# Perceiver block: cross-attention, self-attention and quantised feed-forward layers, two layers

A Trainium2 kernel in Tile, and a series of changes to it. Each change is traced through the code, then its result is given.

The kernel keeps the activations `x` in SBUF as 16 tiles of 128 tokens and runs a cross-attention, a self-attention and a feed-forward part in each of two layers. Layer 0 is a software pipeline over `jobs`: iteration `t` projects one job while earlier jobs pass through scores, softmax, weighted sums and output, and `dequantize` prepares the feed-forward weights a step at a time. TensorE writes projections and transposes to PSUM banks handed out by tag, ScalarE and VectorE read them back, and GpSimd does normalisation helpers and bias rows. Inside `tc.manual_schedule` the four compute engines run in the order of the code, while DMAs from `nc.sync` stay free. Tile derives the waits from tile accesses and gives each tag its `bufs` slots.

## The inputs

The reference program's inputs, by name, type and shape:

~~~text
x: float32 [64, 32, 256]
ctx_1024: float32 [64, 257, 256]
L0_xattn_Wq: float32 [256, 256]
L0_xattn_bq: float32 [256]
L0_xattn_Wk: float32 [256, 256]
L0_xattn_bk: float32 [256]
L0_xattn_Wv: float32 [256, 256]
L0_xattn_bv: float32 [256]
L0_xattn_Wo: float32 [256, 256]
L0_xattn_bo: float32 [256]
L0_attn_Wqkv: float32 [256, 768]
L0_attn_bqkv: float32 [768]
L0_attn_Wout: float32 [256, 256]
L0_attn_bout: float32 [256]
L0_attn_Wgate: float32 [256, 256]
L0_attn_bgate: float32 [256]
L0_attn_pos_bias: float32 [40, 16]
L0_ffn_w_gate: float32 [768, 256]
L0_ffn_w_up: float32 [768, 256]
L0_ffn_w_down: float32 [256, 768]
L1_xattn_Wq: float32 [256, 256]
L1_xattn_bq: float32 [256]
L1_xattn_Wk: float32 [256, 256]
L1_xattn_bk: float32 [256]
L1_xattn_Wv: float32 [256, 256]
L1_xattn_bv: float32 [256]
L1_xattn_Wo: float32 [256, 256]
L1_xattn_bo: float32 [256]
L1_attn_Wqkv: float32 [256, 768]
L1_attn_bqkv: float32 [768]
L1_attn_W1p: float32 [256, 64]
L1_attn_W2p: float32 [256, 64]
L1_attn_plucker_scale: float32 [16]
L1_attn_Wout: float32 [256, 256]
L1_attn_bout: float32 [256]
L1_ffn_w1_w: float32 [1024, 256]
L1_ffn_w1_s: float32 [1024]
L1_ffn_w2_w: float32 [1024, 256]
L1_ffn_w2_s: float32 [1024]
L1_ffn_h1_w: float32 [1024, 1024]
L1_ffn_h1_s: float32 [1024]
L1_ffn_h2_w: float32 [1024, 1024]
L1_ffn_h2_s: float32 [1024]
L1_ffn_w3_w: float32 [256, 1024]
L1_ffn_w3_s: float32 [256]
~~~

## The kernel

This version passes the check below. Parts that the changes do not touch are left out, as marked.

~~~python
from contextlib import ExitStack
from itertools import cycle
import numpy as np
import concourse.bass as bass
import concourse.tile as tile
from concourse import bass_isa, mybir
from concourse._compat import with_exitstack
from concourse.masks import make_identity
F32 = mybir.dt.float32
F32R = mybir.dt.float32r
I32 = mybir.dt.int32
I16 = mybir.dt.int16
AF = mybir.ActivationFunctionType
ALU = mybir.AluOpType
AX = mybir.AxisListType
PSUM = bass.MemoryType.PSUM
B, L, D, S = 64, 32, 256, 257
H, HD = 16, 16
NT = B * L
P = 128
NTILE = NT // P
NST = NTILE // 4
ST = 4 * P
SK = S - 1
F0 = 768
F1 = 1024
NEG = -1.0e30
MAGIC = 12582912.0
QMAX = 32767.0
EPS = 1e-5
_COLS = {}
# ... lines 32 to 39 left out
NCOL = _n
_ROWS = {n: i for i, n in enumerate(
    ("x0_bv", "x0_bo", "a0_bv", "a0_bo", "x1_bv", "x1_bo", "a1_bv", "a1_bo", "w3_s"))}
NROW = len(_ROWS)
F1_W = (("f1_w1", 2, F1), ("f1_w2", 2, F1), ("f1_h1", 8, F1), ("f1_h2", 8, F1), ("f1_w3", 8, D))
M_H8, M_H16, M_CAUSAL, M_BATCH, M_J = 0, 8, 24, 56, 60
NMASK = M_J + 96
def bc(ap, axis, n):
    a = ap.unsqueeze(axis)
    shape = list(a.shape)
    shape[axis] = n
    return a.to_broadcast(shape)
@with_exitstack
def tile_perceiver(ctx: ExitStack, tc: tile.TileContext, d: dict, out: bass.AP):
    nc = tc.nc
    const = ctx.enter_context(tc.tile_pool(name="const", bufs=1))
    small = ctx.enter_context(tc.tile_pool(name="small", bufs=3))
    ps = {}
    def psum_plan(stack, **bufs):
        ps.clear()
        for tag, n in bufs.items():
            ps[tag] = stack.enter_context(
                tc.tile_pool(name=f"ps_{tag}", bufs=n, space=PSUM, reuse_waits="tile")
            )
    def bank(tag):
        tag = tag if tag in ps else "mm"
        return ps[tag].tile([P, 512], F32, tag=tag, name=tag)
    hand_order = {nc.tensor.engine, nc.vector.engine, nc.scalar.engine, nc.gpsimd.engine}
    def mm_bank(i):
        return bank("mm") if i % 2 == 0 or "sc" not in ps else bank("sc")
    x = const.tile([P, NTILE, D], F32, tag="x", name="x")
    x_view = d["x"].rearrange("(t p) e -> p t e", p=P)
    def load_x(n):
        nc.sync.dma_start(x[:, 2 * n : 2 * n + 2, :], x_view[:, 2 * n : 2 * n + 2, :])
    load_x(0)
    cols = const.tile([P, NCOL], F32, tag="cols", name="cols")
    nc.scalar.dma_start(cols, d["cols"])
    masks = const.tile([P, NMASK], F32, tag="masks", name="masks")
    nc.scalar.dma_start(masks, d["masks"])
    upto_f1 = ExitStack()
    rowp = upto_f1.enter_context(tc.tile_pool(name="rowp", bufs=1))
    rows = rowp.tile([P, NROW, D], F32, tag="rows", name="rows")
    def load_rows(queue, a, b):
        queue.dma_start(
            rows[:, a:b].rearrange("p r e -> p (r e)"), d["rows"][a * D : b * D].partition_broadcast(P)
        )
    load_rows(nc.scalar, 0, 2)
    ident = const.tile([P, P], F32, tag="ident", name="ident")
    make_identity(nc, ident)
    eps = const.tile([P, 1], F32, tag="eps", name="eps")
    nc.gpsimd.memset(eps, EPS)
    mhalf = const.tile([P, 1], F32, tag="mhalf", name="mhalf")
    nc.gpsimd.memset(mhalf, -0.5)
    magic = const.tile([P, 1], F32, tag="magic", name="magic")
    nc.gpsimd.memset(magic, MAGIC)
    def col(name, i=0):
        a = _COLS[name][0] + i
        return cols[:, a : a + 1]
    def row(name):
        return rows[:, _ROWS[name], :]
    h8 = masks[:, M_H8 : M_H8 + 8]
# ... lines 101 to 105 left out
    h4 = const.tile([P, 4], F32, tag="h4", name="h4")
    nc.vector.tensor_tensor(h4, h8[:, 0:4], h8[:, 4:8], ALU.add)
    bias_of_head = {}
    for _b in ("x0_bk", "a0_bk", "a1_bk"):
        bh = const.tile([P, 2, 4], F32, tag=f"bh_{_b}", name=f"bh_{_b}")
# ... lines 111 to 113 left out
    x1_bvT = const.tile([P, 2], F32, tag="x1_bvT", name="x1_bvT")
    half_bg = const.tile([P, 2], F32, tag="half_bg", name="half_bg")
    a = _COLS["a0_bg"][0]
    nc.vector.tensor_scalar(half_bg, cols[:, a : a + 2], 0.5, None, ALU.mult)
    def load_w(pool, name, n, kt=2):
        w = pool.tile([P, kt, n], F32, tag=name, name=name)
        nc.sync.dma_start(w, d[name].rearrange("(k p) n -> p k n", p=P))
        return w
    def ln_stats(t0, n, tag):
        st6 = small.tile([P, n, 6], F32, tag=f"st6{tag}", name="st6", bufs=1)
        mv = small.tile([P, n, 2], F32, tag=f"mv{tag}", name="mv", bufs=2)
# ... lines 125 to 127 left out
        rstd = small.tile([P, n], F32, tag=f"rstd{tag}", name="rstd", bufs=2)
        nc.gpsimd.tensor_tensor(rstd, mv[:, :, 1], eps.to_broadcast([P, n]), ALU.add)
        nc.gpsimd.tensor_tensor(rstd, rstd, mhalf.to_broadcast([P, n]), ALU.pow)
        return mv, rstd
    def ln_transposed(pool, t0, stats, i0, dst):
        mv, rstd = stats
        xns = []
        for i in range(4):
            xn = pool.tile([P, D], F32, tag="xn", name="xn", bufs=3)
# ... lines 137 to 155 left out
    def proj_qk(pool, w, c0, src, bias, tag):
        o = pool.tile([P, 2, ST], F32, tag=tag, name=tag, bufs=2)
        for m in range(2):
            pm = proj_T(w, c0 + m * P, src, m)
            nc.scalar.activation(o[:, m, :], pm, AF.Identity, bias=col(bias, m))
        return o
    def row2(pool, name):
        r2 = pool.tile([P, 2, D], F32, tag=f"r_{name}", name="row2", bufs=1)
        nc.gpsimd.tensor_copy(r2, bc(row(name), 1, 2))
        return r2
    def proj_v(w, c0, src, r2, vz):
        pm = bank("mm")
        for i in range(2):
# ... lines 169 to 181 left out
    def pair_scores(qT, kb, extra=None, mask=None):
        if "sc2" in ps:
            sc = ps["sc2"].tile([P, 2, 512], F32, tag="sc2", name="sc2")
        else:
            sc = ps["s4"].tile([P, 4, 512], F32, tag="s4", name="s4")[:, 0:2]
# ... lines 187 to 222 left out
    def pair_masked(pool, sc, mask, bufs=2):
        sm = pool.tile([P, 32, L], F32, tag="sm", name="sm", bufs=bufs)
        nc.vector.tensor_tensor(
            sm, sc.rearrange("p r (x s) -> p (r x) s", s=L), mask, ALU.add
        )
        return sm
    def pair_max(sm):
        mx = small.tile([P, 32], F32, tag="mx", name="mx")
        nc.vector.tensor_reduce(mx, sm, AX.X, ALU.max)
        return mx
    def pair_less(sm, mx, out=None):
        out = sm if out is None else out
        nc.vector.tensor_tensor(out, sm, bc(mx, 2, L), ALU.subtract)
    def pair_rec(pe):
        sums = small.tile([P, 32], F32, tag="sums", name="sums")
        nc.vector.tensor_reduce(sums, pe, AX.X, ALU.add)
        rec = small.tile([P, 32], F32, tag="rec2", name="rec2")
        nc.vector.reciprocal(rec, sums)
        return rec
    def pair_times(pe, rec):
        nc.vector.tensor_tensor(pe, pe, bc(rec, 2, L), ALU.mult)
        return pe
    def pair_turn(pool, pe):
        pt = pool.tile([P, 32, L], F32, tag="pt", name="pt", bufs=1)
        nc.vector.transpose(
            pt.rearrange("p x l -> p (x l)"), pe.rearrange("p x l -> p (x l)")
        )
        return pt
    def by_column(on_dve, dst, src, scale):
        if on_dve:
            nc.vector.tensor_scalar(dst, src, scale, None, ALU.mult)
        else:
            nc.scalar.activation(dst, src, AF.Copy, scale=scale)
    def pair_sums(pool, pb, vz, gate=None, tag="o"):
# ... lines 257 to 270 left out
        oT = pool.tile([P, 2, 2, P], F32, tag="oT2", name="oT2", bufs=2)
# ... lines 272 to 294 left out
    def absmax(dst, src):
        nc.vector.tensor_reduce(dst, src, AX.X, ALU.max, apply_absolute_value=True)
    def normalized(pool, n, stats):
        mv, rstd = stats
        xns = []
        for i in range(2):
            xn = pool.tile([P, D], F32, tag="xn", name="xn", bufs=4)
# ... lines 302 to 306 left out
        return xns
    def transposed(xns, dst, mx=None):
        pt = bank("mm")
        for k in range(2):
# ... lines 311 to 316 left out
        if mx is not None:
            absmax(mx, pt)
    def norm_T(pool, n, dst, mx=None):
        transposed(normalized(pool, n, ln_stats(2 * n, 2, "pr")), dst, mx)
    def proj2(w, c0, src):
# ... lines 322 to 330 left out
    def queries2(pool, w, c0, src, bias):
        return queries_from(pool, proj2(w, c0, src), bias)
    def queries_from(pool, pm, bias):
        q = pool.tile([P, 2, 2 * P], F32, tag="qT", name="qT", bufs=2)
        for m in range(2):
            nc.scalar.activation(q[:, m, :], pm[:, m], AF.Identity, bias=col(bias, m))
        return q
    def add_row2(n, name):
        xs = x[:, 2 * n : 2 * n + 2, :]
        nc.gpsimd.tensor_tensor(xs, xs, bc(row(name), 1, 2), ALU.add)
    j_lines = const.tile([P, P], F32, tag="j_lines", name="j_lines")
    own_head = const.tile([P, 8], F32, tag="own_head", name="own_head")
    def lines_matrices(pool):
        last = pool.tile([96, 6], F32, tag="last6", name="last6")
        nc.vector.tensor_reduce(
            last, jmat.rearrange("p (h c) -> p c h", c=6), AX.X, ALU.add, apply_absolute_value=True
        )
        place = pool.tile([96, 6], F32, tag="place", name="place")
        for c in range(6):
            nc.vector.tensor_copy(place[:, c : c + 1], last[:, 5 - c : 6 - c])
        to = pool.tile([96, 2, 2, 4, 8], F32, tag="to", name="to")
        nc.gpsimd.memset(to, 0.0)
        hh = h16.rearrange("p (m r h) -> p m r h", m=2, r=2)
        for r in range(2):
            for m in range(2):
                nc.vector.tensor_tensor(
                    to[:, r, m, :, 0:6], bc(hh[:, m, r], 2, 6), bc(place, 1, 4), ALU.mult
                )
        to = to.rearrange("p r m h c -> p (r m h c)")
        among = pool.tile([96, 2, 4], F32, tag="among", name="among")
        nc.vector.tensor_tensor(among, hh[:, :, 0], hh[:, :, 1], ALU.add)
        js = pool.tile([96, 96], F32, tag="js", name="js")
        nc.vector.tensor_scalar(js, jmat, col("plk")[:96], None, ALU.mult)
        yield
        pm = bank("mm")
        nc.tensor.matmul(pm[:96, :P], lhsT=js, rhs=to, start=True, stop=True)
        nc.tensor.matmul(
            pm[:, P : P + 8], lhsT=to, rhs=among.rearrange("p m h -> p (m h)"),
            start=True, stop=True,
        )
        half = pool.tile([96, P], F32, tag="half", name="half")
        nc.vector.tensor_copy(half, pm[:96, :P])
        nc.vector.tensor_copy(own_head, pm[:, P : P + 8])
        yield
        pm = bank("mm")
        nc.tensor.matmul(pm[:, :P], lhsT=to, rhs=half, start=True, stop=True)
        nc.vector.tensor_copy(j_lines, pm[:, :P])
    def inverse_root(pool, y, v):
        shape = list(v.shape)
        bits = pool.tile(shape, I32, tag="ir_b", name="ir_b")
# ... lines 381 to 384 left out
        t = pool.tile(shape, F32, tag="ir_t", name="ir_t")
        h = pool.tile(shape, F32, tag="ir_h", name="ir_h")
        nc.vector.tensor_scalar(h, v, -0.5, None, ALU.mult)
        for i in range(3):
# ... lines 389 to 391 left out
            if i == 0:
                yield
    def value_tiles(pool, n):
        vzs = []
        for i in range(n):
            vz = pool.tile([P, 2, 8, 3, HD], F32, tag=f"vz{i}", name=f"vz{i}", bufs=1)
            nc.gpsimd.memset(vz, 0.0)
            vzs.append(vz)
        return cycle(vzs)
    NF = F0 // P
    upto_x1 = ExitStack()
    w_f0 = upto_x1.enter_context(tc.tile_pool(name="w_f0", bufs=1, side="right"))
    wupT = w_f0.tile([P, 2, F0], F32, tag="wupT", name="wupT")
    wgtT = w_f0.tile([P, 2, F0], F32, tag="wgtT", name="wgtT")
    wdnT = w_f0.tile([P, NF, D], F32, tag="wdnT", name="wdnT")
    f0_xT = w_f0.tile([P, NST, 2, ST], F32, tag="f0_xT", name="f0_xT")
    f0_mx = w_f0.tile([P, NTILE // 2], F32, tag="f0_mx", name="f0_mx")
    def dequantize(pool):
        for name, dst, no, ni in (
            ("f0_gt", wgtT, F0, D), ("f0_up", wupT, F0, D), ("f0_dn", wdnT, D, F0),
        ):
            a = no // P
            w = pool.tile([P, a, ni], F32, tag="w", name="w", bufs=1)
            nc.sync.dma_start(w, d[name].rearrange("(a p) i -> p a i", p=P))
            nb = a * ni // 32
            wb = w.rearrange("p a (n e) -> p (a n) e", e=32)
            yield
            s = pool.tile([P, nb], F32, tag="s", name="s", bufs=1)
            nc.vector.tensor_reduce(s, wb, AX.X, ALU.max, apply_absolute_value=True)
            nc.vector.tensor_scalar(s, s, 1.0 / 7.0, 1e-12, ALU.mult, ALU.max)
            rs = pool.tile([P, nb], F32, tag="rs", name="rs", bufs=1)
            nc.vector.reciprocal(rs, s)
            yield
            nc.vector.tensor_tensor(wb, wb, bc(rs, 2, 32), ALU.mult)
            nc.vector.tensor_scalar(w, w, MAGIC, MAGIC, ALU.add, ALU.subtract)
            yield
            nc.vector.tensor_tensor(wb, wb, bc(s, 2, 32), ALU.mult)
            flat = dst.rearrange("p k n -> p (k n)")
            blocks = [(k, j) for k in range(ni // P) for j in range(a)]
            for n0 in range(0, len(blocks), 4):
                yield
                pt = bank("mm")
                for n, (k, j) in enumerate(blocks[n0 : n0 + 4]):
                    nc.tensor.transpose(
                        pt[:, n * P : (n + 1) * P], w[:, j, k * P : (k + 1) * P], ident
                    )
                nc.scalar.copy(flat[:, n0 * P : (n0 + 4) * P], pt)
    def scale_of(mx, tag, pre=None):
        *_, sr = scale_steps(mx, tag, pre)
        return sr
    def scale_steps(mx, tag, pre=None):
        m1 = small.tile([P, 1], F32, tag="m1", name="m1")
        nc.vector.tensor_reduce(m1, mx, AX.X, ALU.max)
        m2 = small.tile([P, 1], F32, tag="m2", name="m2")
        nc.gpsimd.partition_all_reduce(m2, m1, P, bass_isa.ReduceOp.max)
        yield
        s = small.tile([P, 1], F32, tag=f"s{tag}", name="s", bufs=1)
        if pre is not None:
            nc.vector.tensor_tensor(m2, m2, pre, ALU.mult)
        nc.vector.tensor_scalar(s, m2, 1.0 / QMAX, 1e-12, ALU.mult, ALU.max)
        r = small.tile([P, 1], F32, tag=f"r{tag}", name="r", bufs=1)
        nc.vector.reciprocal(r, s)
        if pre is not None:
            nc.vector.tensor_tensor(r, r, pre, ALU.mult)
        yield s, r
    with (
        ExitStack() as psx,
        tc.tile_pool(name="w_l0", bufs=1) as wp,
        tc.tile_pool(name="l0", bufs=1) as pool,
    ):
        psum_plan(psx, mm=4, o=2, sc2=1)
        NP2 = NTILE // 2
        c_view = d["ctx32T"].rearrange("(k p) n -> p k n", p=P)
        cTs = {}
        def load_c(n):
            if n < NP2:
                cTs[n] = wp.tile([P, 2, 2 * P], F32, tag="cT", name="cT", bufs=3)
                nc.sync.dma_start(cTs[n], c_view[:, :, n * 2 * P : (n + 1) * 2 * P])
        load_c(0)
        x0_wv = load_w(wp, "x0_wv", D)
        x0_wk = load_w(wp, "x0_wk", D)
        x0_wq = load_w(wp, "x0_wq", D)
        load_x(1)
# ... lines 475 to 478 left out
        load_x(3)
        load_rows(nc.sync, 2, NROW)
        posb = pool.tile([P, H, L], F32, tag="posb", name="posb")
        nc.sync.dma_start(posb.rearrange("p h s -> p (h s)"), d["posb"])
        _r = _ROWS["x1_bv"] * D
        nc.sync.dma_start(x1_bvT, d["rows"][_r : _r + D].rearrange("(m p) -> p m", p=P))
        a0_wqkv = load_w(wp, "a0_wqkv", 3 * D)
        a0_wg = load_w(wp, "a0_wg", D)
# ... lines 487 to 490 left out
        mask8 = pool.tile([P, 8, L], F32, tag="mask8", name="mask8")
        bias8 = pool.tile([P, 2, 4, L], F32, tag="bias8", name="bias8")
        def bias_heads():
            posr = posb.rearrange("p (m r h) s -> p m r h s", m=2, r=2)
            for r in range(2):
                rs = slice(64 * r, 64 * r + 64)
                for m in range(2):
                    nc.vector.tensor_tensor(
                        bias8[rs, m], posr[rs, m, r], bc(causal[rs], 1, 4), ALU.add
                    )
# ... lines 501 to 503 left out
        order += [("a", n) for n in range(3, 8)]
        jobs = [{"a": k == "a", "n": n} for k, n in order]
        NJ = len(jobs)
        def stats_of_job(w):
            w["stats"] = ln_stats(2 * w["n"], 2, "pr")
        def norm_job(w):
            w["xns"] = normalized(pool, w["n"], w["stats"])
            add_row2(w["n"], "a0_bo" if w["a"] else "x0_bo")
        def inputs_job(w):
            w["xT"] = pool.tile([P, 2, 2 * P], F32, tag="xT", name="xT", bufs=2)
            transposed(w["xns"], w["xT"])
        def values_job(w):
            w["vz"] = next(vzs)
            if w["a"]:
                proj_v(a0_wqkv, 2 * D, w["xT"], r2_a0, w["vz"])
            else:
                proj_v(x0_wv, 0, cTs[w["n"]], r2_x0, w["vz"])
        def queries_job(w):
            if w["a"]:
                w["qT"] = queries2(pool, a0_wqkv, 0, w["xT"], "a0_bq")
            else:
                w["qT"] = queries2(pool, x0_wq, 0, w["xT"], "x0_bq")
        def keys_products(w):
            if w["a"]:
                w["pk"] = proj2(a0_wqkv, D, w["xT"])
            else:
                w["pk"] = proj2(x0_wk, 0, cTs[w["n"]])
                load_c(w["n"] + 3)
        def keys_apart(w):
            kb = w["kb"] = pool.tile([P, 2, 8, 4, L], F32, tag="kb", name="kb", bufs=2)
            bh = bias_of_head["a0_bk" if w["a"] else "x0_bk"]
            for m in range(2):
                for h in range(4):
                    nc.scalar.activation(
                        kb[:, m, :, h, :], w["pk"][:, m].rearrange("p (b l) -> p b l", l=L),
                        AF.Identity, bias=bh[:, m, h : h + 1], scale=h4[:, h : h + 1],
                    )
        def gate_job(w):
            if w["a"]:
                w["gate"] = pool.tile([P, 2, 2 * P], F32, tag="gate", name="gate", bufs=4)
                pm = proj2(a0_wg, 0, w["xT"])
                for m in range(2):
                    nc.scalar.activation(
                        w["gate"][:, m, :], pm[:, m], AF.Tanh, bias=half_bg[:, m : m + 1], scale=0.5
                    )
        def scores_job(w):
            add = bias8.rearrange("p m h s -> p (m h s)") if w["a"] else mask8.rearrange("p x s -> p (x s)")
            sc = pair_scores(w["qT"], w["kb"], mask=(ident, add))
            w["sc"] = sc.rearrange("p r (x s) -> p (r x) s", s=L)
            w["mx"] = pair_max(w["sc"])
        def shift_job(w):
            w["pe"] = pool.tile([P, 32, L], F32, tag="sm", name="sm", bufs=2)
            pair_less(w["sc"], w["mx"], w["pe"])
        def weights_job(w):
            pair_times(w["pe"], pair_rec(w["pe"]))
            w["pt"] = pair_turn(pool, w["pe"])
        def spread_job(w, b0=0, b1=4, dve=()):
            if b0 == 0:
                w["pb"] = pool.tile([P, 32, 4, L], F32, tag="pb", name="pb", bufs=2)
            for b in range(b0, b1):
                by_column(b in dve, w["pb"][:, :, b, :], w["pt"], bmask[:, b : b + 1])
        def sums_job(w):
            w["oT"] = pair_sums(pool, w["pb"], w["vz"], w.get("gate"))
        def out_job(w):
            if w["a"]:
                pair_out(w["n"], w["oT"], a0_wo, scale=0.5)
            else:
                pair_out(w["n"], w["oT"], x0_wo)
        def exp_job(w):
            nc.scalar.activation(w["pe"], w["pe"], AF.Exp)
        def f0_input(w, step):
            n = w["n"]
            if step == 0:
                w["stats"] = ln_stats(2 * n, 2, "pf")
            elif step == 1:
                w["xns"] = normalized(pool, n, w["stats"])
            else:
                transposed(
                    w["xns"], f0_xT[:, n // 2, :, (n % 2) * 2 * P : (n % 2 + 1) * 2 * P],
                    f0_mx[:, n : n + 1],
                )
        def job(i):
            return jobs[i] if 0 <= i < NJ else None
        with tc.manual_schedule(engines=hand_order):
            vzs = value_tiles(pool, 4)
            r2_x0 = row2(pool, "x0_bv")
            stats_of_job(jobs[0])
            norm_job(jobs[0])
            for t in range(NJ):
                proj, soft, turn, sums, done = (job(t - k) for k in range(5))
                f0 = done is not None and done["a"]
                if t < 2:
                    values_job(proj)
                    keys_products(proj)
                if turn:
                    weights_job(turn)
# ... lines 600 to 609 left out
                inputs_job(proj)
                if sums and proj["a"]:
                    out_job(sums)
                if t >= 2:
                    values_job(proj)
                if soft:
                    shift_job(soft)
# ... lines 617 to 622 left out
                if job(t + 1):
                    norm_job(job(t + 1))
                queries_job(proj)
                if t >= 2:
                    keys_products(proj)
                keys_apart(proj)
                gate_job(proj)
                if sums and not proj["a"]:
                    out_job(sums)
                if t == 0:
                    nc.vector.tensor_copy(mask8, bc(causal, 1, 8))
                elif t == 1:
                    r2_a0 = row2(pool, "a0_bv")
                    warm = small.tile([P, 1], F32, tag="m2", name="warm")
                    nc.gpsimd.partition_all_reduce(warm, eps, P, bass_isa.ReduceOp.max)
                elif t == 2:
# ... lines 639 to 642 left out
                for _ in range(2 if 1 <= t <= 3 else 1):
                    next(dequantizing, None)
            for _ in dequantizing:
                pass
            j12, j13, j14, j15 = jobs[NJ - 4 :]
            weights_job(j14)
            sums_job(j13)
# ... lines 650 to 673 left out
            sx, rx = scale_of(f0_mx, "x")
            for st in range(NST):
                xs = f0_xT[:, st].rearrange("p k n -> p (k n)")
                if st % 2 == 0:
                    nc.vector.tensor_scalar(xs, xs, rx, MAGIC, ALU.mult, ALU.add)
                else:
                    nc.scalar.activation(xs, xs, AF.Identity, bias=magic, scale=rx)
                nc.vector.tensor_scalar(xs, xs, MAGIC, sx, ALU.subtract, ALU.mult)
    w_l1 = upto_f1.enter_context(tc.tile_pool(name="w_l1", bufs=1, reuse_waits="tile"))
    x1_wq = load_w(w_l1, "x1_wq", D)
# ... lines 684 to 689 left out
    last_c = const.tile([P, 2, B], F32, tag="last_c", name="last_c")
    ctx_v = d["ctxT"].rearrange("(k p) b s -> p k b s", p=P)
    for k in range(2):
        for b in range(0, B, 16):
            nc.sync.dma_start(last_c[:, k, b : b + 16], ctx_v[:, k, b : b + 16, SK])
    checkp = ExitStack()
    wck_pool = checkp.enter_context(tc.tile_pool(name="wck", bufs=1, side="right", reuse_waits="tile"))
    lost_bits = rowp.tile([P, F1], I32, tag="lost_bits", name="lost_bits")
    nc.gpsimd.memset(lost_bits, 0)
    lost1 = small.tile([P, 1], F32, tag="lost1", name="lost1", bufs=1)
    chunks = [
        (name, k, F1 // n) for name, kt, n in F1_W[2:] + F1_W[:2] for k in range(0, kt, F1 // n)
    ]
    def weights_of(pool, tag, bufs, name, k, step):
        w = pool.tile([P, F1], F32, tag=tag, name=tag, bufs=bufs)
        nc.sync.dma_start(
            w.rearrange("p (k n) -> p k n", k=step),
            d[name].rearrange("(k p) n -> p k n", p=P)[:, k : k + step, :],
        )
        return w
    def or_bits(w):
        nc.vector.tensor_tensor(lost_bits, lost_bits, w.bitcast(I32), ALU.bitwise_or)
    def all_bits():
        nc.vector.tensor_scalar(lost_bits, lost_bits, 0xFFF, None, ALU.bitwise_and)
        nc.vector.tensor_reduce(lost1, lost_bits, AX.X, ALU.max)
    AHEAD = tuple(range(19, 52, 4))
    dram = upto_f1.enter_context(tc.tile_pool(name="x1_dram", bufs=1, space=bass.MemoryType.DRAM))
    kv_pool = upto_f1.enter_context(tc.tile_pool(name="kv", bufs=1, reuse_waits="tile"))
# ... lines 718 to 722 left out
    def ctx_of(pool, b, bufs):
        cts[b] = pool.tile([P, 2, S], F32, tag="ct", name="ct", bufs=bufs)
        nc.sync.dma_start(cts[b], ctx_v[:, :, b, :])
        return cts[b]
    def new_keys():
        return kv_pool.tile([P, 2, S], F32, tag="kb", name="kb", bufs=2)
    def new_values():
        return kv_pool.tile([P, 2, D], F32, tag="vb", name="vb", bufs=3)
    def keys_of(pm, ct, m):
        for k in range(2):
            nc.tensor.matmul(
                pm, lhsT=x1_wk[:, k, m * P : (m + 1) * P], rhs=ct[:, k, :],
                start=(k == 0), stop=(k == 1),
            )
    def biased_keys(kb, pm, m):
        nc.scalar.activation(kb[:, m, :], pm, AF.Identity, bias=col("x1_bk", m))
# ... lines 739 to 745 left out
    def keys(b):
        bs[b]["kb"] = new_keys()
        for m in range(2):
            pm = bank("mm")[:, :S]
            keys_of(pm, cts[b], m)
            biased_keys(bs[b]["kb"], pm, m)
    def values(b):
        vb = bs[b]["vb"] = new_values()
        pm = bank("mm")
        values_of(pm, cts[b])
        nc.vector.tensor_copy(vb.rearrange("p c e -> p (c e)"), pm)
    def ahead_products(i):
        ct = ctx_of(kv_pool, AHEAD[i], 2)
        pms = ahead[i]["pms"] = [bank("mm") for _ in range(3)]
        for m in range(2):
            keys_of(pms[m][:, :S], ct, m)
        values_of(pms[2], ct)
    def ahead_keys(i):
        kb = new_keys()
        for m in range(2):
            biased_keys(kb, ahead[i]["pms"][m][:, :S], m)
        dk = ahead[i]["k"] = dram.tile([P, 2, S], F32, tag=f"dk{i}", name="dk")
        nc.sync.dma_start(dk, kb)
    def ahead_values(i):
        vb = new_values()
        nc.scalar.copy(vb.rearrange("p c e -> p (c e)"), ahead[i]["pms"][2])
        dv = ahead[i]["v"] = dram.tile([P, 2, D], F32, tag=f"dv{i}", name="dv")
        nc.sync.dma_start(dv, vb)
    def ahead_kept(i):
        ahead_keys(i)
        ahead_values(i)
    last_v = dram.tile([B, D], F32, tag="last_v", name="last_v")
    ps4 = ExitStack()
    psum_plan(ps4, pp=4)
    def wide():
        return ps["pp"].tile([P, 2, ST], F32, tag="pp", name="pp")
    def low(t):
        return t.bitcast(I16).rearrange("p (n two) -> p n two", two=2)[:, :, 0]
    with tc.tile_pool(name="f0", bufs=1, reuse_waits="tile") as pool:
        xT = f0_xT
        NC = 2 * NF
        g = pool.tile([P, NF, NT], F32, tag="g", name="g")
        u = pool.tile([P, NF, NT], F32, tag="u", name="u")
        def chunk(t, c):
            return t[:, c // 2, (c % 2) * 1024 : (c % 2 + 1) * 1024]
        def project(w, t, c, mx):
            m, n2 = c // 2, c % 2
            pm = wide()
            for i in range(2):
                for k in range(2):
                    nc.tensor.matmul(
                        pm[:, i, :], lhsT=w[:, k, m * P : (m + 1) * P],
                        rhs=xT[:, 2 * n2 + i, k, :], start=(k == 0), stop=(k == 1),
                    )
            pm = pm.rearrange("p i n -> p (i n)")
            nc.scalar.copy(chunk(t, c), pm)
            absmax(mx[:, c : c + 1], pm)
        mx = small.tile([P, NC], F32, tag="mx_g", name="mx", bufs=1)
        for c in range(NC):
            project(wgtT, g, c, mx)
            or_bits(weights_of(wck_pool, "wck", 2, *chunks[c]))
        checkp.close()
        sigp = ExitStack()
        sig_pool = sigp.enter_context(tc.tile_pool(name="sig", bufs=1, side="right", reuse_waits="tile"))
        sg, rg = scale_of(mx, "g")
        mxu = small.tile([P, NC], F32, tag="mx_u", name="mx", bufs=1)
        mxh = small.tile([P, NC], F32, tag="mx_h", name="mx", bufs=1)
        mxo = small.tile([P, NC], F32, tag="mx_o", name="mx", bufs=1)
        sigs = {}
        def round_gate(c):
            nc.scalar.activation(chunk(g, c), chunk(g, c), AF.Identity, bias=magic, scale=rg)
        def sigmoid(c):
            sigs[c] = sig_pool.tile([P, 1024], F32, tag="sig", name="sig", bufs=2)
            nc.scalar.activation(sigs[c], low(chunk(g, c)), AF.Sigmoid, scale=sg)
        def gate_product(c):
            sig, gm = sigs[c], chunk(g, c)
            nc.vector.tensor_scalar(sig, sig, 192.0, 192.0 + 65535.0 / 65536.0, ALU.add, ALU.min)
            nc.vector.scalar_tensor_tensor(gm, sig, 192.0, low(gm), ALU.subtract, ALU.mult)
        def gate_max(c):
            absmax(mxh[:, c : c + 1], chunk(g, c))
        def gate_step(c):
            gate_product(c)
            if c + 2 < NC:
                round_gate(c + 2)
            if c + 1 < NC:
                sigmoid(c + 1)
            gate_max(c)
        with tc.manual_schedule(engines=hand_order):
# ... lines 834 to 837 left out
            n_gate = 1
            for c in range(NC):
                project(wupT, u, c, mxu)
                if c in (0, 1, 2, 3, 5, 7, 9):
                    gate_step(n_gate)
                    n_gate += 1
            ps4.close()
            ps4 = ExitStack()
            psum_plan(ps4, mm=6, o=2)
            def round_up(c):
                nc.scalar.activation(chunk(u, c), chunk(u, c), AF.Identity, bias=magic, scale=ru)
            def round_h(c):
                nc.scalar.activation(chunk(g, c), chunk(g, c), AF.Identity, bias=magic, scale=rh)
            def product(c):
                um = chunk(u, c)
                nc.vector.tensor_tensor(um, low(chunk(g, c)), low(um), ALU.mult)
                absmax(mxo[:, c : c + 1], um)
# ... lines 855 to 893 left out
            shu = small.tile([P, 1], F32, tag="shu", name="shu", bufs=1)
            nc.vector.tensor_tensor(shu, sh, su, ALU.mult)
            so, ro = scale_of(mxo, "o", shu)
            def tokens(q):
                return u[:, :, q * 2 * P : (q + 1) * 2 * P]
            def round_out(q):
                if q == 0:
                    nc.vector.tensor_scalar(tokens(q), tokens(q), ro, MAGIC, ALU.mult, ALU.add)
                else:
                    nc.scalar.activation(tokens(q), tokens(q), AF.Identity, bias=magic, scale=ro)
            def unbias(q):
                nc.vector.tensor_scalar(tokens(q), tokens(q), MAGIC, None, ALU.subtract)
# ... lines 906 to 963 left out
    w_f1a = ctx.enter_context(tc.tile_pool(name="w_f1a", bufs=1, side="right", reuse_waits="tile"))
    f1_first = {}
    def parts_of(hl, src):
        nc.scalar.copy(hl[:, 0, :], src)
        nc.vector.tensor_tensor(hl[:, 1, :], src, hl[:, 0, :].bitcast(F32), ALU.subtract)
    first_x = ctx.enter_context(
        tc.tile_pool(name="f1_x", bufs=1, side="right", reuse_waits="tile")
    ).tile([P, 2, 2, ST], F32R, tag="f1_x0", name="f1_x0")
    with tc.tile_pool(name="x1", bufs=1, reuse_waits="tile") as pool:
        h2m = pool.tile([P, 2], F32, tag="h2m", name="h2m")
        nc.vector.tensor_reduce(h2m, h8.rearrange("p (r h) -> p h r", h=2), AX.X, ALU.add)
        h2one = pool.tile([P, 2], F32, tag="h2one", name="h2one")
        nc.vector.tensor_scalar(h2one, h2m, 4.0, None, ALU.mult)
        ctx_next = iter(not_ahead[2:])
        def load_ctx():
            b = next(ctx_next, None)
            if b is not None:
                ctx_of(pool, b, 5)
        ts = [{} for _ in range(NTILE)]
        def spread2(t):
            i = t % 2
            qb = pool.tile([P, 2, 4, 2, L], F32, tag="qb", name="qb", bufs=2)
            for m in range(2):
                nc.vector.tensor_tensor(
                    qb[:, m],
                    bc(qTs[t // 2][:, m, i * P : (i + 1) * P].rearrange("p (b l) -> p b l", b=4), 2, 2),
                    bc(bc(h2m, 1, 4), 3, L),
                    ALU.mult,
                )
            ts[t]["qb"] = qb
        def stats_of(n):
            qTs[n] = ln_stats(2 * n, 2, "pr")
        def normalize(n):
            qTs[n] = normalized(pool, n, qTs[n])
            add_row2(n, "x1_bo")
        def inputs(n):
            xT = pool.tile([P, 2, 2 * P], F32, tag="xT", name="xT", bufs=1)
            transposed(qTs[n], xT)
            qTs[n] = xT
        def queries(n):
            qTs[n] = queries2(kv_pool, x1_wq, 0, qTs[n], "x1_bq")
        def scores(b):
            w = bs[b]
            qb, kb = ts[b // 4]["qb"], w["kb"]
            sc = ps["s4"].tile([P, 4, 512], F32, tag="s4", name="s4")
# ... lines 1009 to 1018 left out
        def maxima(b):
            w = bs[b]
            w["nm"] = small.tile([P, 4], F32, tag="nm", name="nm", bufs=3)
            nc.vector.tensor_reduce(w["nm"], w["sc"][:, :, :S], AX.X, ALU.max, negate=True)
            w["pe"] = pool.tile([P, 4, S], F32, tag="pe", name="pe", bufs=2)
            w["sums"] = small.tile([P, 4], F32, tag="sums4", name="sums", bufs=3)
# ... lines 1025 to 1031 left out
        def weights(b):
            w = bs[b]
            pe, t, j = w["pe"], b // 4, b % 4
            rec = small.tile([P, 4], F32, tag="rec4", name="rec", bufs=3)
# ... lines 1036 to 1040 left out
            if j == 0:
                ts[t]["px"] = pool.tile([P, H], F32, tag="px", name="px", bufs=2)
# ... lines 1043 to 1048 left out
        def turn(b):
            pe = bs[b]["pe"]
            pT = pool.tile([P, 2, 4, P], F32, tag="pT", name="pT", bufs=1)
# ... lines 1052 to 1077 left out
        def last_row(t):
            vx = pool.tile([P, D], F32, tag="vx", name="vx", bufs=2)
# ... lines 1080 to 1084 left out
        def close_sums(t):
            w = ts[t]
            w["tmp"] = pool.tile([P, H, HD], F32, tag="tmpx", name="tmpx", bufs=1)
# ... lines 1088 to 1091 left out
            w["o1"] = pool.tile([P, 2, 4, L], F32, tag="o1", name="o1", bufs=1)
# ... lines 1093 to 1101 left out
        def close_turn(t):
            w = ts[t]
            pt = bank("mm")
            for k in range(2):
                nc.tensor.transpose(
                    pt[:, k * P : (k + 1) * P],
                    w["tmp"].rearrange("p h e -> p (h e)")[:, k * P : (k + 1) * P],
                    ident,
                )
            w["oT"] = pool.tile([P, 2, P], F32, tag="oT", name="oT", bufs=1)
# ... lines 1112 to 1115 left out
        def close_out(t):
            py = bank("mm")
            for k in range(2):
                nc.tensor.matmul(
# ... lines 1120 to 1124 left out
        def last_weights(i):
            if i < len(chunks):
                raws[i] = weights_of(pool, "raw", 2, *chunks[i])
            if i > 2 * NF:
                name, k, _ = chunks[i - 1]
                or_bits(raws[i - 1])
                if name in ("f1_w1", "f1_w2"):
                    if k == 0:
                        f1_first[name] = w_f1a.tile([P, 2, F1], F32R, tag=name, name=name)
                    nc.scalar.copy(f1_first[name][:, k, :], raws[i - 1])
            if i == len(chunks):
                all_bits()
        spread2(0)
        for _ in range(5):
            load_ctx()
        vzs = value_tiles(pool, 2)
        NP = 2 * H
        NP2 = NTILE // 2
        lns = []
        for i in range(2):
            ln = pool.tile([P, 2, H, 8], F32, tag=f"ln{i}", name=f"ln{i}")
            nc.gpsimd.memset(ln, 0.0)
            lns.append(ln)
        r2 = row2(pool, "a1_bv")
        jobs = [{} for _ in range(NP2)]
        def a1_stats(n):
            jobs[n]["stats"] = ln_stats(2 * n, 2, "pr")
        def a1_normalize(n):
            w = jobs[n]
            w["xns"] = normalized(pool, n, w["stats"])
            add_row2(n, "a1_bo")
            w["xT"] = pool.tile([P, 2, 2 * P], F32, tag="xT2", name="xT2", bufs=1)
        def points(n):
            w = jobs[n]
            p1 = pool.tile([P, 2, 2, 2, 16], F32, tag="p1", name="p1")
            p2 = pool.tile([P, 2, 2, 2, 16], F32, tag="p2", name="p2")
            pm = bank("mm")
            for i in range(2):
                for k in range(2):
# ... lines 1164 to 1172 left out
        def lines(n):
            w = jobs[n]
            p1, p2 = w["points"]
            a = p1.rearrange("p i r m (h c) -> p (i r m h) c", c=4)
# ... lines 1177 to 1179 left out
            tmp = pool.tile([P, NP, 6], F32, tag="lt", name="lt")
# ... lines 1181 to 1192 left out
            w["ss"] = pool.tile([P, NP], F32, tag="ss", name="ss", bufs=1)
            nc.vector.tensor_reduce(w["ss"], tmp, AX.X, ALU.add)
        def unit_lines(n):
# ... lines 1196 to 1198 left out
            rn = pool.tile([P, NP], F32, tag="rn", name="rn", bufs=1)
# ... lines 1200 to 1202 left out
        def lines_T(n):
# ... lines 1204 to 1209 left out
            w["lT"] = pool.tile([P, 2 * P], F32, tag="lT", name="lT", bufs=1)
            nc.scalar.copy(w["lT"], pt[:, : 2 * P])
        def lines_J(n):
# ... lines 1213 to 1215 left out
            w["jT"] = pool.tile([P, 2 * P], F32, tag="jT", name="jT", bufs=1)
            nc.scalar.copy(w["jT"], pj[:, : 2 * P])
        def spread_J(n, h0, h1, dve=()):
            w = jobs[n]
            if h0 == 0:
                w["jb"] = pool.tile([P, 8, 8, L], F32, tag="jb", name="jb", bufs=1)
# ... lines 1222 to 1226 left out
        def a1_keys(n, m):
            w = jobs[n]
            if m == 0:
                w["kb"] = pool.tile([P, 2, 8, 4, L], F32, tag="kb2", name="kb2", bufs=1)
# ... lines 1231 to 1241 left out
        def a1_queries(n):
            w = jobs[n]
            w["qT"] = queries_from(kv_pool, proj2(a1_wqkv, 0, w["xT"]), "a1_bq")
        def a1_values(n):
            w = jobs[n]
            w["vz"] = next(vzs)
            proj_v(a1_wqkv, 2 * D, w["xT"], r2, w["vz"])
        def a1_scores(n):
            w = jobs[n]
            sc = pair_scores(w["qT"], w["kb"], (w["lT"], w["jb"]))
            w["pe"] = pair_masked(pool, sc, mask0)
        def a1_spread(n, b0, b1, dve=()):
            w = jobs[n]
            if b0 == 0:
                w["pb"] = pool.tile([P, 32, 4, L], F32, tag="pb", name="pb", bufs=1)
# ... lines 1257 to 1259 left out
        def first_xT(n, i):
# ... lines 1261 to 1264 left out
            else:
                xT = pool.tile([P, 2, 2 * P], F32, tag="xT", name="xT", bufs=1)
# ... lines 1267 to 1463 left out
    MF = F1 // P
    out_v = out.rearrange("(t p) e -> p t e", p=P)
    lost2 = small.tile([P, 1], F32, tag="lost2", name="lost2", bufs=1)
    nc.gpsimd.partition_all_reduce(lost2, lost1, P, bass_isa.ReduceOp.max)
    flag = small.tile([P, 1], I32, tag="flag", name="flag", bufs=1)
# ... lines 1469 to 1471 left out
    def load_w3_s(pool):
        w3_s = pool.tile([P, D], F32, tag="w3_s", name="w3_s")
# ... lines 1474 to 1477 left out
    def add_out(pool, t, po, w3_s):
        y = pool.tile([P, D], F32, tag="y", name="y", bufs=2)
        nc.vector.tensor_tensor(y, po[:, :D], w3_s, ALU.mult)
        nc.vector.tensor_tensor(y, y, x[:, t, :], ALU.add)
        nc.sync.dma_start(out_v[:, t, :], y)
    def feed_forward_exact(ctx):
        psum_plan(ctx, tr=2, mm=4, o=2)
        wp = ctx.enter_context(tc.tile_pool(name="w_f1", bufs=1))
        pool = ctx.enter_context(tc.tile_pool(name="f1", bufs=1))
        w3_s = load_w3_s(wp)
        w = dict(f1_first)
        for name, kt, n in F1_W[2:]:
            w[name] = wp.tile([P, kt, n], F32R, tag=name, name=name)
            v = d[name].rearrange("(k p) n -> p k n", p=P)
            step = F1 // n
            for k in range(0, kt, step):
                c = pool.tile([P, step, n], F32, tag="raw", name="raw", bufs=2)
# ... lines 1495 to 1503 left out
        def split(src, dst):
            nc.vector.tensor_copy(dst[:, 0, :], src)
            nc.vector.tensor_tensor(dst[:, 1, :], src, dst[:, 0, :].bitcast(F32), ALU.subtract)
        def parts():
            return pool.tile([P, 2, ST], F32R, tag="hl", name="hl", bufs=15)
        def input_of(st):
            mv, rstd = ln_stats(4 * st, 4, "st")
            xns = []
            for i in range(4):
                xn = pool.tile([P, D], F32, tag="xn", name="xn", bufs=4)
# ... lines 1514 to 1519 left out
            for k in range(2):
# ... lines 1521 to 1525 left out
                hl = pool.tile([P, 2, ST], F32R, tag="xT", name="xT", bufs=2)
# ... lines 1527 to 1530 left out
        for st in range(NST):
# ... lines 1532 to 1534 left out
            for m in range(MF):
# ... lines 1536 to 1539 left out
                sl = pool.tile([P, ST], F32, tag="sl", name="sl", bufs=2)
# ... lines 1541 to 1547 left out
            for name, sc in (("f1_h1", "h1_s"), ("f1_h2", "h2_s")):
                hn = []
                for m in range(MF):
                    pm = bank("mm")
                    mm2(pm, w[name], 0, m * P, h, ST, MF)
                    g = pool.tile([P, ST], F32, tag="sl", name="g", bufs=2)
# ... lines 1554 to 1568 left out
    def feed_forward(ctx):
        psum_plan(ctx, tr=2, mm=2, sc=2, o=2)
        wp = ctx.enter_context(tc.tile_pool(name="w_f1", bufs=1))
        pool = ctx.enter_context(tc.tile_pool(name="f1", bufs=1))
        w3_s = load_w3_s(wp)
        w = {name: load_w(wp, name, n, kt=kt) for name, kt, n in F1_W}
        for st in range(NST):
            xT = pool.tile([P, 2, ST], F32, tag="xT", name="xT", bufs=1)
            ln_transposed(pool, 4 * st, ln_stats(4 * st, 4, "st"), 0, xT)
            h = pool.tile([P, MF, ST], F32, tag="h", name="h", bufs=2)
            for m in range(MF):
                pa = proj_T(w["f1_w1"], m * P, xT, 0)
                sl = pool.tile([P, ST], F32, tag="sl", name="sl", bufs=2)
# ... lines 1582 to 1586 left out
            for name, sc in (("f1_h1", "h1_s"), ("f1_h2", "h2_s")):
                hn = pool.tile([P, MF, ST], F32, tag="h", name="h", bufs=2)
# ... lines 1589 to 1622 left out
def _layout(a):
    T = np.ascontiguousarray
# ... lines 1625 to 1661 left out
def kernel(**inputs):
# ... lines 1663 to 1666 left out
    for name, a in _layout({k: np.asarray(v) for k, v in inputs.items()}).items():
        a = np.ascontiguousarray(a)
        arrays[f"in_{name}_dram"] = a
        aps[name] = nc.dram_tensor(
            f"in_{name}_dram", a.shape, mybir.dt.from_np(a.dtype), kind="ExternalInput"
        ).ap()
    out = nc.dram_tensor("out_0_dram", (NT, D), F32, kind="ExternalOutput").ap()
# ... lines 1674 to 1678 left out
~~~

## The check

Each version is built for the chip and then run in the instruction-level simulator with its race detector on. The run must end, and the outputs must be finite and agree with the reference within bounds. A version can fail by a data race (a PSUM bank conflict among them), a semaphore race, a deadlock, NaN or inf, wrong values, a read of memory that it has not written, or a refusal by the build. The simulator fills memory that was never written with NaN and refuses most reads of bytes that still belong to an earlier tile. Tile gives a tile its slot at its first write; tiles of one tag take their slots in the order in which the code first writes them, while other ready work may be reordered; a deadlock over slots is found when the kernel is built.

## Change 1, to the kernel above

This one passes the check and is taken as given; a later change starts from it.

~~~diff
--- before.py
+++ after.py
@@ -88,6 +88,8 @@
     make_identity(nc, ident)
     eps = const.tile([P, 1], F32, tag="eps", name="eps")
     nc.gpsimd.memset(eps, EPS)
+    ones = const.tile([P, 1], F32, tag="ones", name="ones")
+    nc.gpsimd.memset(ones, 1.0)
     mhalf = const.tile([P, 1], F32, tag="mhalf", name="mhalf")
     nc.gpsimd.memset(mhalf, -0.5)
     magic = const.tile([P, 1], F32, tag="magic", name="magic")
~~~

## Change 2, on top of change 1

~~~diff
--- before.py
+++ after.py
@@ -83,7 +83,6 @@
         queue.dma_start(
             rows[:, a:b].rearrange("p r e -> p (r e)"), d["rows"][a * D : b * D].partition_broadcast(P)
         )
-    load_rows(nc.scalar, 0, 2)
     ident = const.tile([P, P], F32, tag="ident", name="ident")
     make_identity(nc, ident)
     eps = const.tile([P, 1], F32, tag="eps", name="eps")
@@ -393,11 +392,11 @@
             nc.vector.scalar_tensor_tensor(y, t, 1.5, y, ALU.add, ALU.mult)
             if i == 0:
                 yield
-    def value_tiles(pool, n):
+    def value_tiles(pool, n, engine):
         vzs = []
         for i in range(n):
             vz = pool.tile([P, 2, 8, 3, HD], F32, tag=f"vz{i}", name=f"vz{i}", bufs=1)
-            nc.gpsimd.memset(vz, 0.0)
+            engine.memset(vz, 0.0)
             vzs.append(vz)
         return cycle(vzs)
     NF = F0 // P
@@ -438,14 +437,22 @@
                         pt[:, n * P : (n + 1) * P], w[:, j, k * P : (k + 1) * P], ident
                     )
                 nc.scalar.copy(flat[:, n0 * P : (n0 + 4) * P], pt)
-    def scale_of(mx, tag, pre=None):
-        *_, sr = scale_steps(mx, tag, pre)
+    def scale_of(mx, tag, pre=None, room=None):
+        *_, sr = scale_steps(mx, tag, pre, room)
         return sr
-    def scale_steps(mx, tag, pre=None):
+    def scale_steps(mx, tag, pre=None, room=None):
         m1 = small.tile([P, 1], F32, tag="m1", name="m1")
         nc.vector.tensor_reduce(m1, mx, AX.X, ALU.max)
         m2 = small.tile([P, 1], F32, tag="m2", name="m2")
-        nc.gpsimd.partition_all_reduce(m2, m1, P, bass_isa.ReduceOp.max)
+        if room is None:
+            nc.gpsimd.partition_all_reduce(m2, m1, P, bass_isa.ReduceOp.max)
+        else:
+            nc.vector.tensor_scalar(room, ident, m1, None, ALU.mult)
+            pm = bank("o")
+            nc.tensor.matmul(
+                pm[:, :P], lhsT=ones.to_broadcast([P, P]), rhs=room, start=True, stop=True
+            )
+            nc.vector.tensor_reduce(m2, pm[:, :P], AX.X, ALU.max)
         yield
         s = small.tile([P, 1], F32, tag=f"s{tag}", name="s", bufs=1)
         if pre is not None:
@@ -473,6 +480,7 @@
         x0_wv = load_w(wp, "x0_wv", D)
         x0_wk = load_w(wp, "x0_wk", D)
         x0_wq = load_w(wp, "x0_wq", D)
+        load_rows(nc.sync, 0, 2)
         load_x(1)
         load_c(1)
         x0_wo = load_w(wp, "x0_wo", D)
@@ -587,16 +595,19 @@
         def job(i):
             return jobs[i] if 0 <= i < NJ else None
         with tc.manual_schedule(engines=hand_order):
-            vzs = value_tiles(pool, 4)
-            r2_x0 = row2(pool, "x0_bv")
+            vzs = value_tiles(pool, 4, nc.vector)
             stats_of_job(jobs[0])
             norm_job(jobs[0])
+            inputs_job(jobs[0])
+            r2_x0 = row2(pool, "x0_bv")
             for t in range(NJ):
                 proj, soft, turn, sums, done = (job(t - k) for k in range(5))
                 f0 = done is not None and done["a"]
                 if t < 2:
                     values_job(proj)
                     keys_products(proj)
+                if t == 1:
+                    keys_apart(proj)
                 if turn:
                     weights_job(turn)
                 if f0:
@@ -609,7 +620,8 @@
                     f0_input(done, 1)
                 if soft:
                     scores_job(soft)
-                inputs_job(proj)
+                if t > 0:
+                    inputs_job(proj)
                 if sums and proj["a"]:
                     out_job(sums)
                 if t >= 2:
@@ -627,7 +639,8 @@
                 queries_job(proj)
                 if t >= 2:
                     keys_products(proj)
-                keys_apart(proj)
+                if t != 1:
+                    keys_apart(proj)
                 gate_job(proj)
                 if sums and not proj["a"]:
                     out_job(sums)
@@ -635,14 +648,12 @@
                     nc.vector.tensor_copy(mask8, bc(causal, 1, 8))
                 elif t == 1:
                     r2_a0 = row2(pool, "a0_bv")
-                    warm = small.tile([P, 1], F32, tag="m2", name="warm")
-                    nc.gpsimd.partition_all_reduce(warm, eps, P, bass_isa.ReduceOp.max)
-                elif t == 2:
+                elif t == 3:
                     bias_heads()
                     lines_of = lines_matrices(pool)
                 elif t in (5, 6, 7):
                     next(lines_of, None)
-                for _ in range(2 if 1 <= t <= 3 else 1):
+                for _ in range(2 if t == 4 else 1):
                     next(dequantizing, None)
             for _ in dequantizing:
                 pass
@@ -673,7 +684,7 @@
             f0_input(j15, 1)
             f0_input(j14, 2)
             f0_input(j15, 2)
-            sx, rx = scale_of(f0_mx, "x")
+            sx, rx = scale_of(f0_mx, "x", room=pool.tile([P, P], F32, tag="dg", name="dg"))
             for st in range(NST):
                 xs = f0_xT[:, st].rearrange("p k n -> p (k n)")
                 if st % 2 == 0:
@@ -803,9 +814,15 @@
             nc.scalar.copy(chunk(t, c), pm)
             absmax(mx[:, c : c + 1], pm)
         mx = small.tile([P, NC], F32, tag="mx_g", name="mx", bufs=1)
-        for c in range(NC):
-            project(wgtT, g, c, mx)
-            or_bits(weights_of(wck_pool, "wck", 2, *chunks[c]))
+        with tc.manual_schedule(engines=hand_order):
+            wck = [weights_of(wck_pool, "wck", 2, *chunks[c]) for c in range(2)]
+            or_bits(wck[0])
+            for c in range(NC):
+                project(wgtT, g, c, mx)
+                if c + 2 < NC:
+                    wck.append(weights_of(wck_pool, "wck", 2, *chunks[c + 2]))
+                if c + 1 < NC:
+                    or_bits(wck[c + 1])
         checkp.close()
         sigp = ExitStack()
         sig_pool = sigp.enter_context(tc.tile_pool(name="sig", bufs=1, side="right", reuse_waits="tile"))
@@ -1139,7 +1156,7 @@
         spread2(0)
         for _ in range(5):
             load_ctx()
-        vzs = value_tiles(pool, 2)
+        vzs = value_tiles(pool, 2, nc.gpsimd)
         NP = 2 * H
         NP2 = NTILE // 2
         lns = []
~~~

The "x" scale's maximum moves to a matmul with `ones` through a new `dg` tile, the layer-0 prologue is reordered, and the gate projections with their `wck` loads go under `manual_schedule`. Two things are to be checked: whether each `wck` slot's `or_bits` precedes its refill in the fixed order, and whether rows 0 and 1 of `rows` are loaded before `row2` and `add_row2` use them.

`wck` has `bufs=2`, and the loop runs `NC = 2 * NF` = 12 trips. Before it, `weights_of` fills both slots with chunks 0 and 1, and `or_bits(wck[0])` is placed. In trip `c` the load of chunk `c + 2` takes the slot of chunk `c`. Its reader `or_bits(wck[c])` stands before the loop for `c` = 0 and in trip `c - 1` otherwise, so it precedes the refill in the code and `or_bits(wck[c + 2])` on VectorE. Trips 0 to 9 load chunks 2 to 11 and trips 0 to 10 read chunks 1 to 11; each wait is for an instruction earlier in the code.

`load_rows(nc.sync, 0, 2)` stands ahead of the layer-0 `manual_schedule`, on a queue outside `hand_order`. Inside, `norm_job(jobs[0])` reads row 1 through `add_row2`, then `row2(pool, "x0_bv")` reads row 0. Both follow a recorded write, so Tile makes them wait for that DMA's completion; the Trainium skill's DMA page says the full count of 16 means the data has landed.

In the new maximum, each column of `room` has at most one nonzero term, so every output partition receives all 128 values of `m1`. In the reordered prologue, `bias_heads` now writes `bias8` at `t` = 3. A self-attention job normalises tokens whose cross-attention job runs `out_job` three iterations after its projection, so the first such job is job 4 or later and its scores read `bias8` at `t` = 5 or later.

Verdict: it passes the check.

Result: the version passed the check.

## Change 3, on top of change 2

~~~diff
--- before.py
+++ after.py
@@ -444,15 +444,7 @@
         m1 = small.tile([P, 1], F32, tag="m1", name="m1")
         nc.vector.tensor_reduce(m1, mx, AX.X, ALU.max)
         m2 = small.tile([P, 1], F32, tag="m2", name="m2")
-        if room is None:
-            nc.gpsimd.partition_all_reduce(m2, m1, P, bass_isa.ReduceOp.max)
-        else:
-            nc.vector.tensor_scalar(room, ident, m1, None, ALU.mult)
-            pm = bank("o")
-            nc.tensor.matmul(
-                pm[:, :P], lhsT=ones.to_broadcast([P, P]), rhs=room, start=True, stop=True
-            )
-            nc.vector.tensor_reduce(m2, pm[:, :P], AX.X, ALU.max)
+        nc.gpsimd.partition_all_reduce(m2, m1, P, bass_isa.ReduceOp.max)
         yield
         s = small.tile([P, 1], F32, tag=f"s{tag}", name="s", bufs=1)
         if pre is not None:
@@ -480,7 +472,6 @@
         x0_wv = load_w(wp, "x0_wv", D)
         x0_wk = load_w(wp, "x0_wk", D)
         x0_wq = load_w(wp, "x0_wq", D)
-        load_rows(nc.sync, 0, 2)
         load_x(1)
         load_c(1)
         x0_wo = load_w(wp, "x0_wo", D)
~~~

The change takes the matmul branch out of `scale_steps`, so that every maximum uses `partition_all_reduce`, and deletes `load_rows(nc.sync, 0, 2)`. Two things are to be checked: whether the `x0_bv` and `x0_bo` rows of `rows` are written before `row2` and `add_row2` read them, and whether the `dg` tile still passed as `room` can stay without a write or a read.

`_ROWS` numbers `x0_bv` 0 and `x0_bo` 1, and `NROW` is 9. In the version it starts from, two calls divide `rows` between them: `load_rows(nc.sync, 0, 2)` and `load_rows(nc.sync, 2, NROW)`. A row is 256 fp32 values, 1024 bytes per partition. The call that remains writes bytes 2048 to 9215, and the deleted one wrote bytes 0 to 2047.

The readers stay. `norm_job(jobs[0])` calls `add_row2(w["n"], "a0_bo" if w["a"] else "x0_bo")`, which reads row 1 on GpSimd; `r2_x0 = row2(pool, "x0_bv")` follows in the fixed order and reads row 0. The surviving DMA covers neither row, so it gives these reads nothing to wait for, and waiting on it would not fill them. The `add_row2` comes first and reads unwritten bytes of `rows`.

`room` is still a parameter of `scale_of` and `scale_steps`, but `partition_all_reduce` now goes from `m1` to `m2` directly. The `dg` tile has no first write, so it takes no slot and is harmless. The unwritten bias row ends the run.

Verdict: it reads memory that it has not written, or goes out of bounds.

Result: the version read memory that it had not written, or went out of bounds.

~~~text
RuntimeError: Attempt to read data for sbuf tensor rows_70 (id: 9) accessed memory that's uninitialized
~~~

## Change 4, on top of change 2

~~~diff
--- before.py
+++ after.py
@@ -653,7 +653,7 @@
                     lines_of = lines_matrices(pool)
                 elif t in (5, 6, 7):
                     next(lines_of, None)
-                for _ in range(2 if t == 4 else 1):
+                for _ in range(2 if 1 <= t <= 3 else 1):
                     next(dequantizing, None)
             for _ in dequantizing:
                 pass
@@ -684,7 +684,7 @@
             f0_input(j15, 1)
             f0_input(j14, 2)
             f0_input(j15, 2)
-            sx, rx = scale_of(f0_mx, "x", room=pool.tile([P, P], F32, tag="dg", name="dg"))
+            sx, rx = scale_of(f0_mx, "x")
             for st in range(NST):
                 xs = f0_xT[:, st].rearrange("p k n -> p (k n)")
                 if st % 2 == 0:
~~~

The change gives `dequantize` its two steps per iteration at `t` from 1 to 3 in place of 4, and calls `scale_of(f0_mx, "x")` without `room`. Two things are to be checked: whether the "mm" banks that the earlier `dequantize` steps take are free in the hand-written order, and whether `partition_all_reduce` gives every partition of `m2` the maximum before the scale is computed.

For `f0_gt`, `a` = 6 and `ni // P` = 2, which gives 12 blocks in three groups of four. The first four steps of `dequantize` load, scale and round and take no bank; steps five to seven take one "mm" bank each. With one step at `t` = 0 and two at 1, 2 and 3, these fall at `t` = 2, 3 and 3. Each step writes its bank by four transposes and reads it by `nc.scalar.copy` before yielding. The steps close an iteration: the readers of `w["pk"]` in `keys_apart` and of the banks in `queries_from` and `gate_job` already stand earlier in the fixed order. A step's wait for one of these among the four slots therefore points backwards, and no circle forms.

Without `room`, `m1` reduces the eight columns of `f0_mx`, and `partition_all_reduce(m2, m1, P, bass_isa.ReduceOp.max)` spans all 128 partitions. The VectorE `tensor_scalar` that makes `s` reads `m2`, so Tile has it wait for the GpSimd instruction. The Trainium skill's GPSIMD page says such an instruction completes only when all eight cores have landed their writes. `s` and `r` see the finished maximum.

Verdict: it passes the check.

Result: the version passed the check.
